# A change to a kernel

A Trainium2 kernel in raw Bass for eight cores. Each change is traced through the code before it is run; then its result is given, and at the end why.

## The inputs

From the reference program:

~~~python
kernel_name = 'mk_xattn_seq_d4_seqx_r4_e7bea6'
~~~

The reference program's inputs, by name, type and shape, before any split over the cores:

~~~text
x: float32 [8, 112, 256]
ctx_1024: float32 [8, 375, 256]
L0_xattn_sa_wq: float32 [256, 256]
L0_xattn_sa_bq: float32 [256]
L0_xattn_sa_wk: float32 [256, 256]
L0_xattn_sa_bk: float32 [256]
L0_xattn_sa_wv: float32 [256, 256]
L0_xattn_sa_bv: float32 [256]
L0_xattn_sa_wo: float32 [256, 256]
L0_xattn_sa_bo: float32 [256]
L0_xattn_ca_wq: float32 [256, 256]
L0_xattn_ca_bq: float32 [256]
L0_xattn_ca_wk: float32 [256, 256]
L0_xattn_ca_bk: float32 [256]
L0_xattn_ca_wv: float32 [256, 256]
L0_xattn_ca_bv: float32 [256]
L0_xattn_ca_wo: float32 [256, 256]
L0_xattn_ca_bo: float32 [256]
L0_xattn_ln1_g: float32 [256]
L0_xattn_ln1_b: float32 [256]
L0_xattn_ln2_g: float32 [256]
L0_xattn_ln2_b: float32 [256]
L0_xattn_ln3_g: float32 [256]
L0_xattn_ln3_b: float32 [256]
L0_xattn_router_w: float32 [256, 8]
L0_xattn_router_b: float32 [8]
L0_xattn_e_w1: float32 [8, 256, 1024]
L0_xattn_e_b1: float32 [8, 1024]
L0_xattn_e_w2: float32 [8, 1024, 256]
L0_xattn_e_b2: float32 [8, 256]
L1_xattn_ln1_g: float32 [256]
L1_xattn_ln1_b: float32 [256]
L1_xattn_ln2_g: float32 [256]
L1_xattn_ln2_b: float32 [256]
L1_xattn_ln3_g: float32 [256]
L1_xattn_ln3_b: float32 [256]
L1_xattn_a1_wq: float32 [256, 256]
L1_xattn_a1_wk: float32 [256, 256]
L1_xattn_a1_wv: float32 [256, 256]
L1_xattn_a1_wo: float32 [256, 256]
L1_xattn_a1_bo: float32 [256]
L1_xattn_a2_wq: float32 [256, 256]
L1_xattn_a2_wk: float32 [256, 256]
L1_xattn_a2_wv: float32 [256, 256]
L1_xattn_a2_wo: float32 [256, 256]
L1_xattn_a2_bo: float32 [256]
L1_xattn_ff_w1: float32 [256, 2048]
L1_xattn_ff_b1: float32 [2048]
L1_xattn_ff_w2: float32 [1024, 256]
L1_xattn_ff_b2: float32 [256]
L1_xattn_d_q1: float32 [1]
L1_xattn_d_k1: float32 [1]
L1_xattn_d_v1: float32 [1]
L1_xattn_d_w1: float32 [1]
L1_xattn_d_q2: float32 [1]
L1_xattn_d_k2: float32 [1]
L1_xattn_d_v2: float32 [1]
L1_xattn_d_w2: float32 [1]
L2_xattn_ln_g: float32 [256]
L2_xattn_ln_b: float32 [256]
L2_xattn_wq: float32 [256, 1024]
L2_xattn_bq: float32 [1024]
L2_xattn_wkv: float32 [256, 2048]
L2_xattn_bkv: float32 [2048]
L2_xattn_wo: float32 [1024, 256]
L2_xattn_bo: float32 [256]
L3_xattn_ln1_g: float32 [256]
L3_xattn_ln1_b: float32 [256]
L3_xattn_attn_qkv_w: float32 [768, 256]
L3_xattn_attn_qkv_b: float32 [768]
L3_xattn_attn_proj_w: float32 [256, 256]
L3_xattn_attn_proj_b: float32 [256]
L3_xattn_ln2_g: float32 [256]
L3_xattn_ln2_b: float32 [256]
L3_xattn_q_w: float32 [256, 256]
L3_xattn_q_b: float32 [256]
L3_xattn_k_w: float32 [256, 256]
L3_xattn_k_b: float32 [256]
L3_xattn_v_w: float32 [256, 256]
L3_xattn_v_b: float32 [256]
L3_xattn_ca_proj_w: float32 [256, 256]
L3_xattn_ca_proj_b: float32 [256]
L3_xattn_ln3_g: float32 [256]
L3_xattn_ln3_b: float32 [256]
L3_xattn_fc_w: float32 [1024, 256]
L3_xattn_fc_b: float32 [1024]
L3_xattn_proj_w: float32 [256, 1024]
L3_xattn_proj_b: float32 [256]
~~~

## The kernel

This version passes the check below. Parts that the changes do not touch are left out, as marked.

~~~python
from contextlib import ExitStack
import concourse.bass as bass
from concourse import mybir
F32 = mybir.dt.float32
BF16 = mybir.dt.bfloat16
F16 = mybir.dt.float16
U32 = mybir.dt.uint32
ALU = mybir.AluOpType
ACT = mybir.ActivationFunctionType
AX = mybir.AxisListType
NCORES = 8
T, D, M = 112, 256, 375
H = 16
HD, HD2 = D // H, 64
HT = 8
KT = D // 128
C, MC = 3, M // 3
E, FF = 8, 1024
FT = FF // 128
NG, GM = 2, FT // 2
MAGIC = 1.5 * 2.0 ** 23
EPS = 1e-5
NRING = 4
NP = 5
NT = 3
SLOTS = 4
HOME = [0, 1, 2, 3, "ff", "attn", 0, 1]
SLOT = KT * FF + FT * D
COLS = {}
# ... lines 30 to 44 left out
NCOL = sum(n for _, n in COLS.values())
ROWS = {name: i for i, name in enumerate([
# ... lines 47 to 49 left out
NROW = len(ROWS)
WEIGHTS = {
# ... lines 52 to 62 left out
    def __init__(self, name, kind, pre=None, res=None, quant=None, causal=False, cross=False, replace=False, **w):
        self.name, self.kind, self.pre, self.res = name, kind, pre, res
        self.quant, self.causal, self.cross, self.replace, self.w = quant, causal, cross, replace, w
        self.wide = kind == "wide"
        self.hd = HD2 if self.wide else HD
        self.per = 1 if cross else 4
        self.slots = H // self.per
        self.keys = M if cross else T
        self.chunk, self.chunks = (MC, C) if cross else (T, 1)
        self.halves = 2
# ... lines 73 to 78 left out
ROUTE = Layer("route", "route", pre=("L0_xattn_ln2_g", "L0_xattn_ln2_b"), replace=True)
L0LN = Layer("L0ln", "norm", pre=("L0_xattn_ln3_g", "L0_xattn_ln3_b"))
# ... lines 81 to 93 left out
L3CA = Layer("L3ca", "attn", pre=("L3_xattn_ln2_g", "L3_xattn_ln2_b"), res="L3_xattn_ca_proj_b", cross=True,
             q=("L3_xattn_q_w", 0), k=("L3_xattn_k_w", 0), v=("L3_xattn_v_w", 0), o=("L3_xattn_ca_proj_w", 0),
             bq=("L3_xattn_q_b", 0), bk=("L3_xattn_k_b", 0), bv=("L3_xattn_v_b", 0))
L3FF = Layer("L3ff", "gelu", pre=("L3_xattn_ln3_g", "L3_xattn_ln3_b"), res="L3_xattn_proj_b",
             w1=("L3_xattn_fc_w", 0), w2=("L3_xattn_proj_w", 0), b1=("L3_xattn_fc_b", 0))
LAYERS = [L0SA, L0CA, ROUTE, L0LN, L1A1, L1A2, L1FF, L2AT, L3SA, L3CA, L3FF]
BEFORE = {L.name: LAYERS[i - 1] for i, L in enumerate(LAYERS) if i}
SELF_ORDER = {
    "plain": "k0 q0 k1 s0 mx0 q1 s1 mx1 ex0 ex1 v s2 mx2 ve tp0 s3 mx3 rs0 te0 ex2 | tp1 av0 te1 ex3 | tp2 av1 te2 fin0 rs1 |"
             " tp3 av2 te3 tro0 | av3 |",
    "wide": "q0 q1 s0 mx0 q2 s1 mx1 ex0 q3 ex1 s2 mx2 tp0 s3 mx3 rs0 te0 ex2 | tp1 av0 te1 ex3 | tp2 av1 te2 fin0 rs1 |"
            " tp3 av2 te3 tro0 | av3 wh |",
    "quant": "k0 q0 v s0 mx0 s1 mx1 ve ex0 k1 q1 rc0 ex1 s2 mx2 sp0 rc1 s3 mx3 tp0 ex2 sp1 te0 | ex3 rc2 tp1 av0 sp2 te1 |"
             " rc3 tp2 av1 sp3 te2 fin0 | tp3 av2 te3 tro0 | av3 |",
}
def attention_steps(L, gap=(), after=(), fill=()):
    fill = list(fill)
# ... lines 111 to 131 left out
    else:
        for part in SELF_ORDER["wide" if L.wide else "quant" if L.quant else "plain"].split("|"):
            for word in part.split():
                kind = word.rstrip("0123456789")
                out.append((kind, L) + ((int(word[len(kind):]),) if len(kind) < len(word) else ()))
            out += fill.pop(0) if fill else []
    return out + [x for f in fill for x in f] + [("fin", L, 1), ("tro", L, 1)] + ([] if L.cross or L.wide else [("wh", L)]) + [("wo", L)]
def hidden_steps(L, gap=(), after=(), fill=()):
    fill = list(fill)
    out = [("ln", L)] + list(gap) + [("trx", L, 0), ("trx", L, 1), ("xb", L)] + list(after)
    for m in range(FT + 2):
        if m < FT:
            out += [("fg", L, m), ("fa", L, m)] if L.kind == "geglu" else [("fa", L, m)]
        if m >= 2:
            out.append(("f2", L, m - 2))
        if fill:
            out += fill.pop(0)
    return out + [("fx", L)]
def expert_steps(fill):
    out, groups = [], [(e, g) for e in range(E) for g in range(NG)]
    for i in range(len(groups) + 1):
# ... lines 153 to 163 left out
def context(L):
    keys = [[("kc", L, mt), ("kce", L, mt)] for mt in range(KT)]
    values = [[("vc", L, c), ("vce", L, c)] for c in range(C)]
    return keys, values
# ... lines 168 to 190 left out
RING = {"trx", "ctr", "q", "k", "v", "kc", "vc", "k2", "v2", "s", "tro", "wo", "fg", "fa", "eh", "bt", "rt1", "rt2", "rt3"}
EMPTIED_BY = {"v": "ve", "kc": "kce", "vc": "vce", "k2": "k2e", "v2": "v2e", "s": "ex"}
class Plan:
    def __init__(self):
        self.steps = network_steps()
        self.ring = self.order(lambda k, L: k in RING)
        self.slot = self.order(lambda k, L: k == "s")
        self.norm = self.order(lambda k, L: k in ("ln", "cl"))
        self.normed = self.order(lambda k, L: k == "ln")
        self.xb = self.order(lambda k, L: k == "xb")
        self.part = self.order(lambda k, L: k == "v2e" or k in ("ve", "kce", "vce") and not L.quant or k == "q" and L.cross and not L.quant)
        self.int = self.order(lambda k, L: k in ("q", "k", "ve", "kce", "vce") and bool(L.quant))
        self.raw_mask = self.order(lambda k, L: k == "k" and bool(L.quant))
        self.masked_q = self.order(lambda k, L: k == "qm")
        self.summed = self.order(lambda k, L: k == "rc")
        self.quant_max = self.order(lambda k, L: k == "mx" and bool(L.quant))
# ... lines 207 to 209 left out
                by = ("dve", "act") if not st[1].cross else ("act",)
                for eng in by:
                    counts[eng] += 1
                self.scaled[st[1].name, st[2]] = {eng: counts[eng] for eng in by}
        self.tp_act = self.order(lambda k, L: k == "te" and not L.quant)
        self.fin = self.order(lambda k, L: k == "fin")
        self.inverse = self.order(lambda k, L: k == "rs")
        self.y = self.order(lambda k, L: k in ("ew", "fx"))
        self.gate = self.order(lambda k, L: k == "fg")
    def order(self, wanted):
        out = {}
        for st in self.steps:
            if wanted(st[0], st[1]):
                out[self.key(st)] = len(out)
        return out
    @staticmethod
    def key(st):
        return (st[0], st[1].name if st[1] else "moe") + st[2:]
D_NAMES = ["L1_xattn_d_q1", "L1_xattn_d_k1", "L1_xattn_d_v1", "L1_xattn_d_w1",
           "L1_xattn_d_q2", "L1_xattn_d_k2", "L1_xattn_d_v2", "L1_xattn_d_w2"]
def network(nc, t, out):
    plan = Plan()
    steps, key_of = plan.steps, plan.key
    with ExitStack() as ctx:
        def sb(name, shape, dt=F32):
            return ctx.enter_context(nc.sbuf_tensor(name, shape, dt))
        def sem(name):
            return ctx.enter_context(nc.semaphore(name))
        def bank(name, dt=F32):
            return ctx.enter_context(nc.psum_tensor(name, [128, 512 if dt == F32 else 1024], dt))
        ident, ident16, identh = sb("ident", [128, 128]), sb("ident16", [128, 128], BF16), sb("identh", [128, 128], F16)
# ... lines 241 to 251 left out
        def col(name, i=0, n=1):
            return cols[:, COLS[name][0] + i:COLS[name][0] + i + n]
        def row(name):
            return rows[:, ROWS[name], :]
# ... lines 256 to 262 left out
        def span(buf, at, k, n):
            return buf[:, at:at + k * n].rearrange("p (k n) -> p k n", k=k)
# ... lines 265 to 277 left out
        LATE = [(2, L1_ATTN), (3, ["L2_xattn_wkv"]), ("ff", ["L1_xattn_ff_w1", "L1_xattn_ff_w2"]),
# ... lines 279 to 284 left out
                k, n = WEIGHTS[name][0] // 128, WEIGHTS[name][1]
                weight[name] = span(buf, at, k, n)
                at += k * n
        w_in = {name: sem("in_" + name) for name in weight}
        expert_in = [sem(f"expert_in{e}") for e in range(E)]
        x, xb, xn = sb("x", [T, D]), sb("xb", [T, D]), sb("xn", [T, D])
        hT = sb("hT", [128, KT, T])
        cT, ctok, cnT = sb("cT", [128, KT, M]), sb("ctok", [T, D]), sb("cnT", [128, KT, T])
        stats, mv, nrm = sb("stats", [T, 2, 6]), sb("mv", [T, 2, 2]), sb("nrm", [T, 2, 2])
        qT = sb("qT", [128, 8, T])
        qS = sb("q_split", [128, KT, 2, T], F16)
        qI = sb("q_int", [128, KT, T], BF16)
        raw = sb("raw", [128, 2, M])
# ... lines 298 to 307 left out
        P = sb("P", [128, NP, 4 * T])
        w2_low = sb("w2_low", [128, FT * D], F16)
        PT = sb("P_turned", [128, NT, 2 * 4 * T + 16], F16)
        PTI = PT[:].bitcast(BF16)
# ... lines 312 to 314 left out
        OT = sb("OT", [128, 8, T])
        hid = sb("hid", [128, 2, FT, T])
# ... lines 317 to 329 left out
        ring = [bank(f"ring{i}") for i in range(NRING)]
        TP = [bank(f"turned{i}") for i in range(2)]
        O = [bank(f"attn_out{i}") for i in range(2)]
        Y = O
        s = {n: sem(n) for n in [
            "ident_in", "cols_in", "half_in", "x_in", "ctx_in", "ctok_in", "rows_in", "route_in", "tables_done", "rows_done", "pad_done",
            "ring_full", "xb_done", "pool_chain", "dve_chain", "act_chain", "stat_done", "rstd_done", "xn_done", "ctok_normed",
            "part_done", "clipped", "int_done", "int_act", "q_masked", "max_done", "rq_done", "rc_done", "whole_max", "scaled_dve",
            "scaled_act", "tp_done", "tp_hi", "turned", "av_done",
            "inverse_done", "fin_done", "y_full", "y_free", "hid_split", "w2_high", "w2_split", "b1_high", "b1_split", "gate_full", "rt_max", "rt_exp", "rt_gap", "rt_w", "comb_done", "stored"]}
        ring_free = [sem(f"ring_free{i}") for i in range(NRING)]
        def ring_bank(key):
            return ring[plan.ring[key] % NRING]
        def ring_mark(key):
            return ring_free[plan.ring[key] % NRING]
        def wait_full(eng, key):
            eng.wait_ge(s["ring_full"], plan.ring[key] + 1)
        def wait_emptied(eng, key):
            u = plan.ring[key]
            eng.wait_ge(ring_free[u % NRING], u // NRING + 1)
        def wait_bank(eng, key):
            u = plan.ring[key]
            if u >= NRING:
                eng.wait_ge(ring_free[u % NRING], u // NRING)
        def wait_x(eng, L):
            if L is L0SA:
                eng.wait_ge(s["x_in"], 16)
            elif L is L0LN:
                eng.wait_ge(s["y_free"], plan.y["ew", "moe", E - 1] + 1)
            else:
                B = BEFORE[L.name]
                if B is L0LN:
                    eng.wait_ge(s["xn_done"], plan.normed["ln", B.name] + 1)
                elif "o" in B.w:
                    wait_emptied(eng, ("wo", B.name))
                else:
                    eng.wait_ge(s["y_free"], plan.y["fx", B.name] + 1)
        def wait_hT(eng, L, kind="trx"):
            for kt in range(KT):
                wait_emptied(eng, (kind, L.name, kt))
        def wait_weight(eng, w):
            eng.wait_ge(w_in[w[0]], 16)
        def wait_turned(eng, j):
            eng.wait_ge(s["turned"], j + 1)
        def wait_scaled(eng, L, n):
            for by, count in plan.scaled[L.name, n].items():
                eng.wait_ge(s["scaled_" + by], count)
        def wtile(w, kt, c0, n):
            return weight[w[0]][:, kt, w[1] + c0:w[1] + c0 + n]
        def parity(L):
            return LAYERS.index(L) % 2
        by_slot = {j: k for k, j in plan.slot.items()}
        def slot_before(j, back):
            return by_slot[j - back]
        layer_of = {L.name: L for L in LAYERS}
        def inv_delta(L, which):
            i = 4 * (L.quant - 1) + "qkvw".index(which)
            return dinv[:, i:i + 1]
        def raw_slot(key):
            return plan.int[key] % 2
        def wait_raw(eng, key):
            eng.wait_ge(s["int_done"], plan.int[key] - 1)
            done = sum(before[0] == "k" and v < plan.int[key] - 1 for before, v in plan.int.items())
            if done:
                eng.wait_ge(s["int_act"], done)
        def quant_source(st):
            kind, L = st[0], st[1]
            ringkey = ({"ve": "v", "kce": "kc", "vce": "vc"}.get(kind, kind), L.name) + st[2:]
            p, n = {"q": (128, T), "k": (128, T), "ve": (T, D), "kce": (128, M), "vce": (MC, D)}[kind]
            return ringkey, p, n, kind[0]
        def scores_in(L, n):
            return L.per * L.keys
        def load(sp, name):
            sp.dma_start(weight[name], t[name].rearrange("(k p) n -> p k n", p=128)).then_inc(w_in[name], 16)
        def load_expert(sp, e):
            for name, place in zip(("L0_xattn_e_w1", "L0_xattn_e_w2"), expert[e]):
                sp.dma_start(place, t[name][e].rearrange("(k p) n -> p k n", p=128)).then_inc(expert_in[e], 16)
        with nc.Block() as block:
            @block.sync
            def _(sp):
# ... lines 410 to 426 left out
                load(sp, "L0_xattn_router_w")
                sp.dma_start(ctok[:], t["ctx_1024"][0:T, :]).then_inc(s["ctok_in"], 16)
                sp.dma_start(iota[:], t["iota"]).then_inc(s["route_in"], 16)
                sp.dma_start(rb_row[:], t["L0_xattn_router_b"].rearrange("(o e) -> o e", o=1).to_broadcast([T, E])
# ... lines 431 to 436 left out
                for name in ("L3_xattn_k_w", "L3_xattn_v_w"):
                    load(sp, name)
                wait_full(sp, ("wo", "L0ca"))
                load_expert(sp, HOME.index("attn"))
                for e in range(SLOTS + 2, E):
                    sp.wait_ge(s["y_full"], plan.y["ew", "moe", HOME.index(HOME[e])] + 1)
                    load_expert(sp, e)
                for place, names in LATE:
                    last_use = E - 1 - HOME[::-1].index(place)
                    sp.wait_ge(s["y_full"], plan.y["ew", "moe", last_use] + 1)
                    for name in names:
                        load(sp, name)
                sp.wait_ge(s["y_free"], plan.y["fx", "L3ff"] + 1)
                sp.dma_start(out, x[:]).then_inc(s["stored"], 16)
                sp.wait_ge(s["stored"], 16)
            @block.tensor
            def _(pe):
                pe.wait_ge(s["ident_in"], 16)
                for st in steps:
                    kind, L, a, key = st[0], st[1], st[2:], key_of(st)
# ... lines 457 to 459 left out
                    if kind in ("trx", "ctr"):
                        src = ctok if kind == "ctr" else xn if L.pre else x
                        if kind == "ctr":
                            pe.wait_ge(s["ctok_normed"], 1)
                        elif L.pre:
                            pe.wait_ge(s["xn_done"], plan.normed["ln", L.name] + 1)
                        else:
                            wait_x(pe, L)
                        kt, = a
                        pe.transpose(to[:, 0:T], src[:, kt * 128:(kt + 1) * 128], ident[0:T, 0:T]).then_inc(s["ring_full"], 1)
                    elif kind in ("q", "k", "k2", "fg", "fa"):
                        m, = a
                        src = cnT if kind == "k2" else hT
                        w = L.w["w1" if kind[0] == "f" else kind[0]]
                        c0 = m * 128 + (FF if kind == "fg" else 0)
                        wait_weight(pe, w)
                        for i in range(2 if kind == "q" and L.wide else 1):
                            c = c0 + (m + i) * 128 if kind == "q" and L.wide else c0
                            for kt in range(KT):
                                wait_emptied(pe, ("ctr" if kind == "k2" else "trx", L.name, kt))
                                last = pe.matmul(to[:, i * T:(i + 1) * T], wtile(w, kt, c, 128), src[:, kt, :], start=kt == 0, stop=kt == KT - 1)
                        last.then_inc(s["ring_full"], 1)
                    elif kind in ("v", "v2"):
                        src, c0, n = (cnT, a[0] * D, D) if kind == "v2" else (hT, 0, D)
                        wait_weight(pe, L.w["v"])
                        for kt in range(KT):
                            wait_emptied(pe, ("ctr" if kind == "v2" else "trx", L.name, kt))
                            last = pe.matmul(to[0:T, 0:n], src[:, kt, :], wtile(L.w["v"], kt, c0, n),
                                             start=kt == 0, stop=kt == KT - 1)
                        last.then_inc(s["ring_full"], 1)
                    elif kind == "kc":
                        pe.wait_ge(s["ctx_in"], 16)
# ... lines 492 to 597 left out
                    elif kind == "tro":
                        half, = a
                        nk = 4 if L.wide else 1
                        pe.wait_ge(s["fin_done"], plan.fin["fin", L.name, half] + 1)
                        for i in range(nk):
                            last = pe.transpose(to[:, i * T:(i + 1) * T], Osb[:, half, i * 128:(i + 1) * 128], ident[0:T, 0:T])
                        last.then_inc(s["ring_full"], 1)
                    elif kind in ("wh", "wo"):
                        nk = 8 if L.wide else KT
                        key = ("wo", L.name)
                        half, to = int(kind == "wo"), ring_bank(key)
                        if kind == "wh":
                            wait_bank(pe, key)
                            wait_weight(pe, L.w["o"])
                        wait_emptied(pe, ("tro", L.name, half))
                        for kt in range(half * nk // 2, (half + 1) * nk // 2):
                            last = pe.matmul(to[0:T, 0:D], OT[:, kt, :], wtile(L.w["o"], kt, 0, D), start=kt == 0, stop=kt == nk - 1)
                        if half:
                            last.then_inc(s["ring_full"], 1)
                    elif kind == "f2":
                        m, = a
                        wait_emptied(pe, ("fa", L.name, m))
                        wait_weight(pe, L.w["w2"])
                        last = pe.matmul(Y[0][0:T, 0:D], hid[:, 0, m, :], wtile(L.w["w2"], m, 0, D), start=m == 0, stop=m == FT - 1)
                        if m == FT - 1:
                            last.then_inc(s["y_full"], 1)
                    elif kind == "eh":
                        e, g = a
                        at = e * FT + g * GM
                        pe.wait_ge(s["b1_split"], 1)
                        pe.matmul(to[:, 0:GM * T].rearrange("p (m n) -> p m n", m=GM), b1_parts[:],
                                  tile_rows[:, at:at + GM].unsqueeze(2).to_broadcast([128, GM, T]), start=True, stop=False)
                        pe.wait_ge(expert_in[e], 32)
                        wait_hT(pe, ROUTE)
                        for i in range(GM):
                            m = g * GM + i
                            for kt in range(KT):
                                last = pe.matmul(to[:, i * T:(i + 1) * T], expert[e][0][:, kt, m * 128:(m + 1) * 128],
                                                 hT[:, kt, :], start=False, stop=i == GM - 1 and kt == KT - 1)
                        last.then_inc(s["ring_full"], 1)
                    elif kind == "ey":
                        e, g = a
                        pe.wait_ge(s["hid_split"], e * NG + g + 1)
                        if g == 0 and e >= 2:
                            pe.wait_ge(s["y_free"], plan.y["ew", "moe", e - 2] + 1)
                        pe.wait_ge(s["w2_split"], e * NG + g + 1)
                        for m in range(g * GM, (g + 1) * GM):
# ... lines 645 to 652 left out
                    elif kind == "rt1":
                        wait_hT(pe, L)
                        wait_weight(pe, ("L0_xattn_router_w", 0))
                        for kt in range(KT):
                            last = pe.matmul(to[0:T, 0:E], hT[:, kt, :], router_w[:, kt, :], start=kt == 0, stop=kt == KT - 1)
                        last.then_inc(s["ring_full"], 1)
                    elif kind == "rt2":
                        pe.wait_ge(s["comb_done"], 1)
                        pe.transpose(to[0:E, 0:T], comb[:], ident[0:T, 0:T]).then_inc(s["ring_full"], 1)
                    elif kind == "rt3":
                        wait_emptied(pe, ("rt2", L.name))
                        pe.wait_ge(s["route_in"], 80)
                        pe.matmul(to[0:T, 0:D], cbT, eb2[:], start=True, stop=True).then_inc(s["ring_full"], 1)
            @block.scalar
            def _(act):
                act.wait_ge(s["pad_done"], 1)
                act.activation(touched[:], neghalf[:], ACT.Exp)
                for st in steps:
                    kind, L, a, key = st[0], st[1], st[2:], key_of(st)
                    if kind in RING and kind not in EMPTIED_BY:
                        frm = ring_bank(key)
                    if kind == "cols":
                        act.wait_ge(s["cols_in"], 16)
                    elif kind == "tables":
                        act.wait_ge(s["tables_done"], 1)
                    elif kind in ("ve", "kce", "vce") and L.quant:
                        ringkey, p, n, which = quant_source(st)
                        i = raw_slot(key)
                        wait_full(act, ringkey)
                        if plan.int[key] >= 2:
                            wait_raw(act, key)
                        act.activation(raw[0:p, i, 0:n], ring_bank(ringkey)[0:p, 0:n], ACT.Copy, bias=MAGIC,
                                       scale=inv_delta(L, which)[0:p]).then_inc(ring_mark(ringkey), 1)
                    elif kind == "k" and L.quant:
                        mt, = a
# ... lines 688 to 794 left out
                    elif kind == "rt2":
                        wait_full(act, key)
                        act.activation(cbT, frm[0:E, 0:T], ACT.Copy).then_inc(ring_mark(key), 1)
            @block.gpsimd
            def _(pool):
                chain = [0]
                def link(ins):
                    chain[0] += 1
                    ins.then_inc(s["pool_chain"], 1)
                    pool.wait_ge(s["pool_chain"], chain[0])
                pool.wait_ge(s["rows_in"], 16)
                link(pool.tensor_tensor(row("L0_xattn_ln1_b"), row("L0_xattn_ln1_b"), row("L0_xattn_ca_bo"), ALU.add))
                pool.wait_ge(s["pad_done"], 1)
                for st in steps:
                    kind, L, a, key = st[0], st[1], st[2:], key_of(st)
                    if kind == "cols":
                        pool.wait_ge(s["cols_in"], 16)
                    elif kind == "tables":
                        pool.wait_ge(s["tables_done"], 1)
                    elif kind == "xb" and L.replace:
                        pool.wait_ge(s["xn_done"], plan.normed["ln", L.name] + 1)
                        link(pool.tensor_tensor(xb[:], xn[:], row(L.pre[0]), ALU.mult))
                        pool.tensor_tensor(xb[:], xb[:], row(L.pre[1]), ALU.add).then_inc(s["xb_done"], 1)
                    elif kind == "xb":
                        if L.pre:
                            pool.wait_ge(s["xn_done"], plan.normed["ln", L.name] + 1)
                        else:
                            wait_x(pool, L)
                        pool.tensor_tensor(xb[:], x[:], row(L.res), ALU.add).then_inc(s["xb_done"], 1)
                    elif kind in ("ln", "cl"):
                        i = plan.norm[key]
                        pool.wait_ge(s["stat_done"], i + 1)
                        slot = kind == "cl"
                        pool.tensor_tensor(nrm[:, slot, 1:2], nrm[:, slot, 0:1], neghalf[0:T, :], ALU.pow).then_inc(s["rstd_done"], 1)
                    elif kind == "mx" and L.quant:
                        n, = a
                        j = plan.slot["s", L.name, n]
                        pool.wait_ge(s["whole_max"], plan.quant_max[key] + 1)
                        if j >= 4:
                            wait_emptied(pool, slot_before(j, 4))
                        pool.tensor_scalar(negm[:, j % 4, 0:L.per], negmax[:, j % 4, 0:L.per],
                                           dmul[0:T, 2 * (L.quant - 1):2 * L.quant - 1], None, ALU.mult).then_inc(s["max_done"], 1)
                    elif kind == "rc":
                        n, = a
                        j = plan.slot["s", L.name, n]
                        pool.wait_ge(s["rc_done"], plan.summed[key] + 1)
                        if plan.summed[key] >= 4:
                            before = slot_before(j, 4)
                            wait_scaled(pool, layer_of[before[1]], before[2])
                        pool.tensor_scalar(rq[:, j % 4, 0:L.per], rsum[:, j % 4, 0:L.per], inv_delta(L, "w")[0:T], None, ALU.mult
                                           ).then_inc(s["rq_done"], 1)
            @block.vector
            def _(dve):
                chain = [0]
                def link(ins):
                    chain[0] += 1
                    ins.then_inc(s["dve_chain"], 1)
                    dve.wait_ge(s["dve_chain"], chain[0])
                dve.memset(neghalf[:], -0.5)
                dve.memset(PT[:], 0.0).then_inc(s["pad_done"], 1)
                for st in steps:
# ... lines 856 to 860 left out
                    elif kind == "tables":
# ... lines 862 to 867 left out
                        at = COLS[L2AT.w["bk"][0]][0] + L2AT.w["bk"][1]
                        dve.tensor_tensor(wide_bias[:], cols[:, at:at + 8].unsqueeze(2).to_broadcast([128, 8, 2]),
                                          wide_masks.unsqueeze(1).to_broadcast([128, 8, 2]), ALU.mult)
                        dve.tensor_scalar(magic_masked[:], masks, -MAGIC, None, ALU.mult).then_inc(s["tables_done"], 1)
                    elif kind in ("ln", "cl"):
                        i, slot = plan.norm[key], kind == "cl"
                        src, dst = (ctok, ctok) if slot else (x, xn)
                        if slot:
                            dve.wait_ge(s["ctok_in"], 16)
                        else:
                            wait_x(dve, L)
                        link(dve.bn_stats(stats[:, slot, :], src[:]))
                        link(dve.bn_aggr(mv[:, slot, :], stats[:, slot, :]))
                        r = nrm[:, slot, :]
                        dve.tensor_scalar(r[:, 0:1], mv[:, slot, 1:2], EPS, None, ALU.add).then_inc(s["stat_done"], 1)
                        if slot:
                            continue
                        if L is L0LN:
                            dve.wait_ge(s["rows_in"], 16)
                            link(dve.scalar_tensor_tensor(xn[:], src[:], mv[:, slot, 0:1], row(L.pre[0]), ALU.subtract, ALU.mult))
                        dve.wait_ge(s["rstd_done"], i + 1)
                        if L is L0LN:
                            dve.scalar_tensor_tensor(x[:], xn[:], r[:, 1:2], row(L.pre[1]), ALU.mult, ALU.add).then_inc(s["xn_done"], 1)
                        else:
                            dve.tensor_scalar(dst[:], src[:], mv[:, slot, 0:1], r[:, 1:2], ALU.subtract, ALU.mult
                                              ).then_inc(s["xn_done"], 1)
                    elif kind == "cln":
                        i = plan.norm["cl", L.name]
                        dve.wait_ge(s["rstd_done"], i + 1)
                        dve.tensor_scalar(ctok[:], ctok[:], mv[:, 1, 0:1], nrm[:, 1, 1:2], ALU.subtract, ALU.mult
                                          ).then_inc(s["ctok_normed"], 1)
                    elif kind in ("trx", "ctr"):
                        kt, = a
                        wait_full(dve, key)
                        dst = (cnT if kind == "ctr" else hT)[:, kt, :]
                        if L.pre:
                            ins = dve.tensor_scalar(dst, frm[:, 0:T], col(L.pre[0], kt), col(L.pre[1], kt), ALU.mult, ALU.add)
                        else:
                            ins = dve.tensor_copy(dst, frm[:, 0:T])
                        ins.then_inc(ring_mark(key), 1)
                    elif kind in ("q", "k", "ve", "kce", "vce") and L.quant:
                        ringkey, p, n, which = quant_source(st)
                        r = raw[0:p, raw_slot(key), 0:n]
                        if kind in ("q", "k"):
# ... lines 912 to 914 left out
                            dve.tensor_scalar(r, ring_bank(ringkey)[0:p, 0:n], inv_delta(L, which)[0:p], MAGIC, ALU.mult, ALU.add
                                              ).then_inc(ring_mark(ringkey), 1)
                        wait_emptied(dve, ringkey)
                        dve.tensor_scalar(r, r, MAGIC - 128.0, MAGIC + 127.0, ALU.max, ALU.min).then_inc(s["clipped"], 1)
# ... lines 919 to 1034 left out
                    elif kind == "fin":
# ... lines 1036 to 1045 left out
                        else:
                            dve.wait_ge(s["inverse_done"], plan.inverse["rs", L.name, half] + 1)
                            dve.wait_ge(s["av_done"], last_slot + 1)
                            ins = dve.tensor_tensor(Osb[:, half, 0:w].rearrange("p (h d) -> p h d", h=nh),
                                                    src.rearrange("p (h d) -> p h d", h=nh),
                                                    rout[:, hs].unsqueeze(2).to_broadcast([T, nh, L.hd]), ALU.mult)
                        ins.then_inc(s["fin_done"], 1)
                    elif kind == "tro":
                        half, = a
# ... lines 1055 to 1061 left out
                                ins = dve.tensor_scalar(OT[:, half, :], frm[:, 0:T], bias, None, ALU.add)
                            else:
                                ins = dve.tensor_tensor(dst, src, bias.unsqueeze(2).to_broadcast([128, nk, T]), ALU.add)
                        else:
                            ins = dve.tensor_copy(dst, src)
                        ins.then_inc(ring_mark(key), 1)
                    elif kind == "wo":
                        wait_full(dve, key)
                        dve.wait_ge(s["xb_done"], plan.xb["xb", L.name] + 1)
                        dve.tensor_tensor(x[:], frm[0:T, 0:D], xb[:], ALU.add).then_inc(ring_mark(key), 1)
                    elif kind == "fx":
                        dve.wait_ge(s["y_full"], plan.y[key] + 1)
                        dve.wait_ge(s["xb_done"], plan.xb["xb", L.name] + 1)
                        dve.tensor_tensor(x[:], Y[0][0:T, 0:D], xb[:], ALU.add).then_inc(s["y_free"], 1)
                    elif kind == "fa" and L.kind == "geglu":
                        m, = a
                        wait_full(dve, key)
                        wait_emptied(dve, ("fg", L.name, m))
                        dve.scalar_tensor_tensor(hid[:, 0, m, :], frm[:, 0:T], col(L.w["b1"][0], m), gate[:, m % 2, :],
                                                 ALU.add, ALU.mult).then_inc(ring_mark(key), 1)
                    elif kind == "ws":
                        e, g = a
                        ms = slice(g * GM, (g + 1) * GM)
                        dve.wait_ge(s["w2_high"], e * NG + g + 1)
                        dve.tensor_tensor(w2_halves[e % 2][1][:, ms, :], expert[e][1][:, ms, :], w2_halves[e % 2][0][:, ms, :],
                                         ALU.subtract).then_inc(s["w2_split"], 1)
                    elif kind == "bt":
                        dve.wait_ge(s["b1_high"], 1)
                        dve.wait_ge(s["half_in"], 16 * 3)
                        dve.tensor_tensor(b1_parts[64:128, :], frm[64:128, 0:128], b1_parts[64:128, :], ALU.subtract
                                          ).then_inc(ring_mark(key), 1)
                        dve.tensor_tensor(tile_rows[:], identh[:, 0:64], identh[:, 64:128], ALU.add).then_inc(s["b1_split"], 1)
                    elif kind == "eh":
                        e, g = a
# ... lines 1096 to 1139 left out
_NAMES = ["L0_xattn_e_w1", "L0_xattn_e_w2", "L0_xattn_e_b2", "L0_xattn_router_b"]
def kernel(**inputs):
# ... lines 1142 to 1153 left out
    arrays["causal16"] = _np.tile(_np.where(_np.tri(T) > 0, 0.0, -1e30), (1, 4)).astype(bf16)
    arrays["iota"] = _np.tile(_np.arange(E, dtype=_np.float32), (T, 1))
    masks = (_np.arange(128)[:, None] // HD == _np.arange(HT)).astype(_np.float32)
    wide = (_np.arange(128)[:, None] // HD2 == _np.arange(2)).astype(_np.float32)
# ... lines 1158 to 1172 left out
    for name, a in list(arrays.items()) + list(per_core.items()):
# ... lines 1174 to 1177 left out
        aps[name] = nc.dram_tensor(f"in_{name}_dram", one.shape, mybir.dt.from_np(one.dtype), kind="ExternalInput").ap()
    out = nc.dram_tensor("out_dram", (T, D), F32, kind="ExternalOutput").ap()
# ... lines 1180 to 1183 left out
~~~

## The check

Each version is built for the chip and then run in the instruction-level simulator with its race detector on. The run must end, and the outputs must be finite and agree with the reference within bounds. A version can fail by a data race, a semaphore race, a deadlock, NaN or inf, wrong values, a read of memory that it has not written, or a refusal by the build. The simulator fills memory that was never written with NaN and refuses most reads of bytes that still belong to an earlier tile.

## Change 1, to the kernel above

~~~diff
--- before.py
+++ after.py
@@ -97,6 +97,7 @@
 L3FF = Layer("L3ff", "gelu", pre=("L3_xattn_ln3_g", "L3_xattn_ln3_b"), res="L3_xattn_proj_b",
              w1=("L3_xattn_fc_w", 0), w2=("L3_xattn_proj_w", 0), b1=("L3_xattn_fc_b", 0))
 LAYERS = [L0SA, L0CA, ROUTE, L0LN, L1A1, L1A2, L1FF, L2AT, L3SA, L3CA, L3FF]
+REPLACED = [LAYERS[i - 1] for i, L in enumerate(LAYERS) if L.replace]
 BEFORE = {L.name: LAYERS[i - 1] for i, L in enumerate(LAYERS) if i}
 SELF_ORDER = {
     "plain": "k0 q0 k1 s0 mx0 q1 s1 mx1 ex0 ex1 v s2 mx2 ve tp0 s3 mx3 rs0 te0 ex2 | tp1 av0 te1 ex3 | tp2 av1 te2 fin0 rs1 |"
@@ -135,11 +136,14 @@
                 kind = word.rstrip("0123456789")
                 out.append((kind, L) + ((int(word[len(kind):]),) if len(kind) < len(word) else ()))
             out += fill.pop(0) if fill else []
-    return out + [x for f in fill for x in f] + [("fin", L, 1), ("tro", L, 1)] + ([] if L.cross or L.wide else [("wh", L)]) + [("wo", L)]
+    out += [x for f in fill for x in f] + [("rx", L)] + ([] if L.cross or L.wide else [("wh", L)])
+    return out + [("fin", L, 1), ("tro", L, 1), ("wo", L)]
 def hidden_steps(L, gap=(), after=(), fill=()):
     fill = list(fill)
     out = [("ln", L)] + list(gap) + [("trx", L, 0), ("trx", L, 1), ("xb", L)] + list(after)
     for m in range(FT + 2):
+        if m == 2:
+            out.append(("rx", L))
         if m < FT:
             out += [("fg", L, m), ("fa", L, m)] if L.kind == "geglu" else [("fa", L, m)]
         if m >= 2:
@@ -197,6 +201,7 @@
         self.slot = self.order(lambda k, L: k == "s")
         self.norm = self.order(lambda k, L: k in ("ln", "cl"))
         self.normed = self.order(lambda k, L: k == "ln")
+        self.whole = self.order(lambda k, L: k == "xb" and L.replace)
         self.xb = self.order(lambda k, L: k == "xb")
         self.part = self.order(lambda k, L: k == "v2e" or k in ("ve", "kce", "vce") and not L.quant or k == "q" and L.cross and not L.quant)
         self.int = self.order(lambda k, L: k in ("q", "k", "ve", "kce", "vce") and bool(L.quant))
@@ -213,6 +218,7 @@
                 self.scaled[st[1].name, st[2]] = {eng: counts[eng] for eng in by}
         self.tp_act = self.order(lambda k, L: k == "te" and not L.quant)
         self.fin = self.order(lambda k, L: k == "fin")
+        self.copied = self.order(lambda k, L: k in ("wo", "fx") and L not in REPLACED)
         self.inverse = self.order(lambda k, L: k == "rs")
         self.y = self.order(lambda k, L: k in ("ew", "fx"))
         self.gate = self.order(lambda k, L: k == "fg")
@@ -288,6 +294,7 @@
         w_in = {name: sem("in_" + name) for name in weight}
         expert_in = [sem(f"expert_in{e}") for e in range(E)]
         x, xb, xn = sb("x", [T, D]), sb("xb", [T, D]), sb("xn", [T, D])
+        diag = sb("diag", [T, T])
         hT = sb("hT", [128, KT, T])
         cT, ctok, cnT = sb("cT", [128, KT, M]), sb("ctok", [T, D]), sb("cnT", [128, KT, T])
         stats, mv, nrm = sb("stats", [T, 2, 6]), sb("mv", [T, 2, 2]), sb("nrm", [T, 2, 2])
@@ -333,7 +340,7 @@
         Y = O
         s = {n: sem(n) for n in [
             "ident_in", "cols_in", "half_in", "x_in", "ctx_in", "ctok_in", "rows_in", "route_in", "tables_done", "rows_done", "pad_done",
-            "ring_full", "xb_done", "pool_chain", "dve_chain", "act_chain", "stat_done", "rstd_done", "xn_done", "ctok_normed",
+            "ring_full", "xb_done", "pool_chain", "dve_chain", "act_chain", "stat_done", "x_copied", "rstd_done", "xn_done", "xn_whole", "ctok_normed",
             "part_done", "clipped", "int_done", "int_act", "q_masked", "max_done", "rq_done", "rc_done", "whole_max", "scaled_dve",
             "scaled_act", "tp_done", "tp_hi", "turned", "av_done",
             "inverse_done", "fin_done", "y_full", "y_free", "hid_split", "w2_high", "w2_split", "b1_high", "b1_split", "gate_full", "rt_max", "rt_exp", "rt_gap", "rt_w", "comb_done", "stored"]}
@@ -352,18 +359,29 @@
             if u >= NRING:
                 eng.wait_ge(ring_free[u % NRING], u // NRING)
         def wait_x(eng, L):
+            B = BEFORE.get(L.name)
             if L is L0SA:
                 eng.wait_ge(s["x_in"], 16)
             elif L is L0LN:
                 eng.wait_ge(s["y_free"], plan.y["ew", "moe", E - 1] + 1)
+            elif B is L0LN:
+                eng.wait_ge(s["xn_done"], plan.normed["ln", B.name] + 1)
+            elif "o" in B.w:
+                wait_full(eng, ("wo", B.name))
             else:
-                B = BEFORE[L.name]
-                if B is L0LN:
-                    eng.wait_ge(s["xn_done"], plan.normed["ln", B.name] + 1)
-                elif "o" in B.w:
-                    wait_emptied(eng, ("wo", B.name))
-                else:
-                    eng.wait_ge(s["y_free"], plan.y["fx", B.name] + 1)
+                eng.wait_ge(s["y_full"], plan.y["fx", B.name] + 1)
+        def x_of(L):
+            B = BEFORE.get(L.name)
+            if B in (None, ROUTE, L0LN):
+                return x[:]
+            return (ring_bank(("wo", B.name)) if "o" in B.w else Y[0])[0:T, 0:D]
+        def wait_copied(eng, B):
+            eng.wait_ge(s["x_copied"], plan.copied["wo" if "o" in B.w else "fx", B.name] + 1)
+        def x_mark(L):
+            B = BEFORE[L.name]
+            if B in (ROUTE, L0LN):
+                return None
+            return ring_mark(("wo", B.name)) if "o" in B.w else s["y_free"]
         def wait_hT(eng, L, kind="trx"):
             for kt in range(KT):
                 wait_emptied(eng, (kind, L.name, kt))
@@ -447,6 +465,7 @@
                     for name in names:
                         load(sp, name)
                 sp.wait_ge(s["y_free"], plan.y["fx", "L3ff"] + 1)
+                wait_copied(sp, L3FF)
                 sp.dma_start(out, x[:]).then_inc(s["stored"], 16)
                 sp.wait_ge(s["stored"], 16)
             @block.tensor
@@ -466,7 +485,21 @@
                         else:
                             wait_x(pe, L)
                         kt, = a
-                        pe.transpose(to[:, 0:T], src[:, kt * 128:(kt + 1) * 128], ident[0:T, 0:T]).then_inc(s["ring_full"], 1)
+                        if kind == "trx" and L.pre:
+                            pe.matmul(to[:, 0:T], xn[:, kt * 128:(kt + 1) * 128], diag[:], start=True, stop=True
+                                      ).then_inc(s["ring_full"], 1)
+                        else:
+                            pe.transpose(to[:, 0:T], src[:, kt * 128:(kt + 1) * 128], ident[0:T, 0:T]).then_inc(s["ring_full"], 1)
+                    elif kind == "rx":
+                        pe.wait_ge(s["xb_done"], plan.xb["xb", L.name] + 1)
+                        if "o" in L.w:
+                            key = ("wo", L.name)
+                            opens = not (L.cross or L.wide)
+                            if opens:
+                                wait_bank(pe, key)
+                            pe.matmul(ring_bank(key)[0:T, 0:D], ident[0:T, 0:T], xb[:], start=opens, stop=False)
+                        else:
+                            pe.matmul(Y[0][0:T, 0:D], ident[0:T, 0:T], xb[:], start=True, stop=False)
                     elif kind in ("q", "k", "k2", "fg", "fa"):
                         m, = a
                         src = cnT if kind == "k2" else hT
@@ -611,14 +644,15 @@
                             wait_weight(pe, L.w["o"])
                         wait_emptied(pe, ("tro", L.name, half))
                         for kt in range(half * nk // 2, (half + 1) * nk // 2):
-                            last = pe.matmul(to[0:T, 0:D], OT[:, kt, :], wtile(L.w["o"], kt, 0, D), start=kt == 0, stop=kt == nk - 1)
+                            last = pe.matmul(to[0:T, 0:D], OT[:, kt, :], wtile(L.w["o"], kt, 0, D),
+                                             start=kt == 0 and (L.cross or L.wide), stop=kt == nk - 1)
                         if half:
                             last.then_inc(s["ring_full"], 1)
                     elif kind == "f2":
                         m, = a
                         wait_emptied(pe, ("fa", L.name, m))
                         wait_weight(pe, L.w["w2"])
-                        last = pe.matmul(Y[0][0:T, 0:D], hid[:, 0, m, :], wtile(L.w["w2"], m, 0, D), start=m == 0, stop=m == FT - 1)
+                        last = pe.matmul(Y[0][0:T, 0:D], hid[:, 0, m, :], wtile(L.w["w2"], m, 0, D), start=False, stop=m == FT - 1)
                         if m == FT - 1:
                             last.then_inc(s["y_full"], 1)
                     elif kind == "eh":
@@ -675,6 +709,17 @@
                         act.wait_ge(s["cols_in"], 16)
                     elif kind == "tables":
                         act.wait_ge(s["tables_done"], 1)
+                    elif kind == "trx" and L.pre and a[0] == 1:
+                        wait_full(act, key)
+                        act.activation(hT[:, 1, :], frm[:, 0:T], ACT.Identity, bias=col(L.pre[1], 1), scale=col(L.pre[0], 1)
+                                       ).then_inc(ring_mark(key), 1)
+                    elif kind == "wo" and L not in REPLACED:
+                        wait_full(act, key)
+                        act.activation(x[:], frm[0:T, 0:D], ACT.Copy).then_inc(s["x_copied"], 1)
+                    elif kind == "fx":
+                        act.wait_ge(s["y_full"], plan.y[key] + 1)
+                        cs = slice(D // 2, D) if L is L3FF else slice(0, D)
+                        act.activation(x[:, cs], Y[0][0:T, cs], ACT.Copy).then_inc(s["x_copied"], 1)
                     elif kind in ("ve", "kce", "vce") and L.quant:
                         ringkey, p, n, which = quant_source(st)
                         i = raw_slot(key)
@@ -812,12 +857,14 @@
                     elif kind == "tables":
                         pool.wait_ge(s["tables_done"], 1)
                     elif kind == "xb" and L.replace:
-                        pool.wait_ge(s["xn_done"], plan.normed["ln", L.name] + 1)
+                        pool.wait_ge(s["xn_whole"], plan.whole["xb", L.name] + 1)
                         link(pool.tensor_tensor(xb[:], xn[:], row(L.pre[0]), ALU.mult))
                         pool.tensor_tensor(xb[:], xb[:], row(L.pre[1]), ALU.add).then_inc(s["xb_done"], 1)
                     elif kind == "xb":
                         if L.pre:
                             pool.wait_ge(s["xn_done"], plan.normed["ln", L.name] + 1)
+                            if x_mark(L):
+                                wait_copied(pool, BEFORE[L.name])
                         else:
                             wait_x(pool, L)
                         pool.tensor_tensor(xb[:], x[:], row(L.res), ALU.add).then_inc(s["xb_done"], 1)
@@ -871,26 +918,31 @@
                         dve.tensor_scalar(magic_masked[:], masks, -MAGIC, None, ALU.mult).then_inc(s["tables_done"], 1)
                     elif kind in ("ln", "cl"):
                         i, slot = plan.norm[key], kind == "cl"
-                        src, dst = (ctok, ctok) if slot else (x, xn)
                         if slot:
                             dve.wait_ge(s["ctok_in"], 16)
+                            src = ctok[:]
                         else:
                             wait_x(dve, L)
-                        link(dve.bn_stats(stats[:, slot, :], src[:]))
+                            src = x_of(L)
+                        link(dve.bn_stats(stats[:, slot, :], src))
                         link(dve.bn_aggr(mv[:, slot, :], stats[:, slot, :]))
-                        r = nrm[:, slot, :]
-                        dve.tensor_scalar(r[:, 0:1], mv[:, slot, 1:2], EPS, None, ALU.add).then_inc(s["stat_done"], 1)
+                        dve.tensor_scalar(nrm[:, slot, 0:1], mv[:, slot, 1:2], EPS, None, ALU.add).then_inc(s["stat_done"], 1)
                         if slot:
                             continue
+                        mean, rstd = mv[:, 0, 0:1], nrm[:, 0, 1:2]
                         if L is L0LN:
                             dve.wait_ge(s["rows_in"], 16)
-                            link(dve.scalar_tensor_tensor(xn[:], src[:], mv[:, slot, 0:1], row(L.pre[0]), ALU.subtract, ALU.mult))
+                            dve.scalar_tensor_tensor(xn[:], src, mean, row(L.pre[0]), ALU.subtract, ALU.mult)
+                            dve.wait_ge(s["rstd_done"], i + 1)
+                            dve.scalar_tensor_tensor(x[:], xn[:], rstd, row(L.pre[1]), ALU.mult, ALU.add).then_inc(s["xn_done"], 1)
+                            continue
+                        if x_mark(L) and BEFORE[L.name] not in REPLACED:
+                            wait_copied(dve, BEFORE[L.name])
+                        ins = dve.tensor_scalar(xn[:], src, mean, None, ALU.subtract)
+                        if x_mark(L):
+                            ins.then_inc(x_mark(L), 1)
                         dve.wait_ge(s["rstd_done"], i + 1)
-                        if L is L0LN:
-                            dve.scalar_tensor_tensor(x[:], xn[:], r[:, 1:2], row(L.pre[1]), ALU.mult, ALU.add).then_inc(s["xn_done"], 1)
-                        else:
-                            dve.tensor_scalar(dst[:], src[:], mv[:, slot, 0:1], r[:, 1:2], ALU.subtract, ALU.mult
-                                              ).then_inc(s["xn_done"], 1)
+                        dve.tensor_scalar(diag[:], ident[0:T, 0:T], rstd, None, ALU.mult).then_inc(s["xn_done"], 1)
                     elif kind == "cln":
                         i = plan.norm["cl", L.name]
                         dve.wait_ge(s["rstd_done"], i + 1)
@@ -898,6 +950,8 @@
                                           ).then_inc(s["ctok_normed"], 1)
                     elif kind in ("trx", "ctr"):
                         kt, = a
+                        if kind == "trx" and L.pre and kt == 1:
+                            continue
                         wait_full(dve, key)
                         dst = (cnT if kind == "ctr" else hT)[:, kt, :]
                         if L.pre:
@@ -1065,14 +1119,11 @@
                         else:
                             ins = dve.tensor_copy(dst, src)
                         ins.then_inc(ring_mark(key), 1)
-                    elif kind == "wo":
-                        wait_full(dve, key)
-                        dve.wait_ge(s["xb_done"], plan.xb["xb", L.name] + 1)
-                        dve.tensor_tensor(x[:], frm[0:T, 0:D], xb[:], ALU.add).then_inc(ring_mark(key), 1)
-                    elif kind == "fx":
+                    elif kind == "xb" and L.replace:
+                        dve.tensor_scalar(xn[:], xn[:], nrm[:, 0, 1:2], None, ALU.mult).then_inc(s["xn_whole"], 1)
+                    elif kind == "fx" and L is L3FF:
                         dve.wait_ge(s["y_full"], plan.y[key] + 1)
-                        dve.wait_ge(s["xb_done"], plan.xb["xb", L.name] + 1)
-                        dve.tensor_tensor(x[:], Y[0][0:T, 0:D], xb[:], ALU.add).then_inc(s["y_free"], 1)
+                        dve.tensor_copy(x[:, 0:D // 2], Y[0][0:T, 0:D // 2]).then_inc(s["y_free"], 1)
                     elif kind == "fa" and L.kind == "geglu":
                         m, = a
                         wait_full(dve, key)
~~~

### Trace

1. The hunks in order:
   - `REPLACED` lists the layers in front of `replace` layers.
   - `attention_steps` adds `rx` and moves `wh` ahead of `fin`/`tro` 1. `hidden_steps` puts `rx` at m == 2.
   - `Plan` gains `whole` and `copied`. New SBUF `diag` [112,112] takes 448 B per partition. New semaphores are `x_copied` and `xn_whole`.
   - `wait_x` now waits on `ring_full` or `y_full`. `x_of`, `wait_copied` and `x_mark` are new. The final store also waits for the copy.
   - PE: `trx` with `pre` becomes a matmul of `xn` with `diag`. `rx` adds `xb` through the identity. The start flags of `wh`/`wo`/`f2` change.
   - ACT: takes over `trx` 1 and the copies of `wo`/`fx` to `x`.
   - Pool: the replace `xb` waits on `xn_whole`. The plain `xb` waits for the copy.
   - DVE: `ln` is rewritten and loses a `link`, `trx` 1 is skipped, the `wo`/`fx` adds are removed, and the in-place `xn` scaling is new.

2. Do the accumulation groups still open exactly once? For a plain or quant layer, `rx` uses `start=opens` True, `wh` (kt 0) has start False, and `wo` (kt 1) stops. For a wide layer, `wh` stands in `SELF_ORDER`, so kt 0 starts, `rx` adds with start False, and `wo` takes kt 4 to 7. The cross order of `wh` is left out (attention_steps). For a hidden layer, `rx` at m = 2 starts and `f2` 0 to 7 add. Each visible group opens once.

3. Can `wh`, now ahead of `tro` 1, stall on its bank? Let `wo` have ring index u. Without fill, the plain order gives tro1 = u-1, tro0 = u-2, s3 = u-3, s2 = u-4. `wait_bank` needs u-4 emptied, which is `ex2`, and ACT reaches that without help from `tro` 1. `rx` needs `xb_done`; the pool's `xb` needs `xn_done` and the earlier `x_copied`, and neither depends on this `wo`. No cycle appears in these lines.

4. Is the `diag` matmul right? out[d, t] = sum over s of xn[s, d] * diag[s, t] = xn[t, d] * rstd[t], with K = 112 and M = 128: the normalized transpose. Operands are fp32 from SBUF and the output is PSUM. `diag` is written before `xn_done`, on which PE waits. The centred `xn` comes from an earlier DVE instruction, and the later increment covers it on a strict FIFO queue, much as `pad_done` covers `neghalf`. The values hold.

5. Does `x_mark(L)` meet a missing key for L0SA? `BEFORE[L.name]` has no entry for it. Its constructor is left out. The first pool link adds `ca_bo` to `ln1_b`, which fits a first layer without `pre` and an L0ca that replaces. Such a layer has no `ln`, and its `xb` takes `wait_x`. The visible evidence points away from this fault.

6. The copies: for a non-replaced predecessor, ACT reads the `wo` bank after `ring_full`, and DVE's `bn_stats` reads the same bank after the same count. `wait_copied(dve, ...)` comes only after the statistics. For L3ff, ACT reads columns 128 to 255 of `Y[0]` while DVE reads 0 to 127. The Trainium skill's PSUM page says that two engines on one bank and quadrant collide even on two reads. Nothing orders these two, so this is a possible bank conflict. Whether the detector reports a pair of reads is not shown.

7. L0ln: the removed line was `link(dve.scalar_tensor_tensor(xn[:], ...))`. It incremented `dve_chain` and waited for that increment. Now the instruction carries no increment. Next stands `dve.wait_ge(s["rstd_done"], i + 1)`, and then `scalar_tensor_tensor(x[:], xn[:], rstd, ...)` reads all of `xn`.

8. Does the wait on `rstd_done` stand in for the link? Its chain starts at `tensor_scalar(nrm[:, slot, 0:1], ...).then_inc(s["stat_done"], 1)`, issued before the `xn` write. The pool waits for `stat_done` i+1, computes the power and increments `rstd_done`. With i as L0ln's index, all of that can finish while the write of the 256 columns of `xn` is in flight. So the wait says nothing about that write. DVE's queue is in order, but the skill's VectorE page states that the DRAIN does not make a same-engine read after write safe, and that a semaphore is needed. The surrounding code agrees: `bn_stats` and `bn_aggr` are linked, and the quant clip waits for its own earlier increment. The write and the read of `xn` are unordered on every schedule.

9. The in-place scaling at a replace `xb`: `dve.tensor_scalar(xn[:], xn[:], ...)` overwrites both halves. DVE previously waited for `trx` 0 and 1; now kt == 1 does `continue`, so only `trx` 0's `ring_full` has been seen. PE's `trx` 1 reads `xn[:, 128:256]`, and only ACT waits for it. If `xb` follows `trx` 1 directly, as in `hidden_steps`, a second race exists. The positions for L0ca and ROUTE lie in left-out lines (attention_steps, network_steps), so this stays possible. The read of the centred `xn` itself is ordered, through PE's wait on `xn_done` and DVE's wait on `trx` 0.

10. Are other reuses safe? The next layer's pool write of `xb` waits for `x_copied` of the predecessor, whose full group includes the `rx` read. The copies write `x` on ACT. The next copy comes after the next `xb` read, since its group contains `rx`, which waited for `xb_done`. The new ACT Identity reads PSUM and writes `hT` in SBUF with [128,1] scale and bias, which is legal. `hT` half 1 is awaited through the same ring mark.

11. Weighing: the sums, the groups and the visible semaphore counts hold. The unlinked `xn` in L0ln has no closing line and is met on every schedule. The possible overwrite of `xn` under `trx` 1 and the shared-bank reads fall into the same class. The forecast is a data race, reported by the detector before values are compared; the residual doubt is whether it tracks hazards within DVE, which the kernel's own links suggest it does.

Verdict before the run: it fails with a data race (chance of passing: 14 in 100).

### Result

The version failed with a data race.

~~~text
RaceCondition: Single-core race (core 0)
WRITE(xn) without proper synchronization with prior op READ(xn) which is PE instruction #101, but this WRITE is only synchronized with PE instructions through #100.
Prior Instruction I-299 :  PE Matmult wait:S[xn_done]>=1 out=[dt.float32@ring0_set:[[512, 128], [1, 112]]] in=[dt.float32@diag_set:[[112, 112], [1, 112]], dt.float32@xn_set+128:[[256, 112], [1, 128]]] start_tensor_calc=True stop_tensor_calc=True tile_size=(128, 128) tile_position=(0, 0)  update:S[ring_full]++1
Current Instruction I-3395 : DVE TensorScalarPtr out=[dt.float32@xn_set:[[256, 112], [1, 256]]] in=[dt.float32@xn_set:[[256, 112], [1, 256]], dt.float32@nrm_set+1:[[4, 112], [1, 1]]] op0=AluOpType.mult reverse0=False op1=AluOpType.bypass reverse1=False apply_transpose=False is_tensor_scalar_addr=False is_scalar_tensor_tensor=False is_tensor_tensor_scan=False negate_second_output=False  update:S[xn_whole]++1
~~~

## Trying a fix

Step 9 found this: I-299 is `trx` 1 reading `xn_set+128` as PE #101, while DVE's I-3395 is ordered only through #100. DVE must wait for `trx` 1's `ring_full` before scaling. The lost link of steps 7 and 8, likewise a missing order on `xn`, is restored.

~~~diff
--- before.py
+++ after.py
@@ -933,5 +933,5 @@
                         if L is L0LN:
                             dve.wait_ge(s["rows_in"], 16)
-                            dve.scalar_tensor_tensor(xn[:], src, mean, row(L.pre[0]), ALU.subtract, ALU.mult)
+                            link(dve.scalar_tensor_tensor(xn[:], src, mean, row(L.pre[0]), ALU.subtract, ALU.mult))
                             dve.wait_ge(s["rstd_done"], i + 1)
                             dve.scalar_tensor_tensor(x[:], xn[:], rstd, row(L.pre[1]), ALU.mult, ALU.add).then_inc(s["xn_done"], 1)
@@ -1121,4 +1121,5 @@
                         ins.then_inc(ring_mark(key), 1)
                     elif kind == "xb" and L.replace:
+                        wait_full(dve, ("trx", L.name, 1))
                         dve.tensor_scalar(xn[:], xn[:], nrm[:, 0, 1:2], None, ALU.mult).then_inc(s["xn_whole"], 1)
                     elif kind == "fx" and L is L3FF:
~~~

The new wait follows PE's last transposing read of `xn` and, through `xn_done`, the centring write. PE's `trx` 1 waits for nothing that the scaling produces, so a deadlock is unlikely. The link closes the read of `xn` in L0ln and keeps its own count. What remains is the left-out cross order, where `rx` joins an accumulation group, and the concurrent PSUM reads of step 6, should the detector count them. Chance of passing: 77 in 100.

The patched version failed with a data race.

~~~text
PsumBankConflict: PSUM bank conflict (core 0): Activation READ(ring2) and the earlier DVE READ(ring2) both use PSUM bank 2, partitions 0-31, and nothing orders them: the earlier instruction is DVE instruction #238 and engine Activation is only synchronized with DVE instructions through #237. Two engines may not access one 2048-byte PSUM bank within the same 32-partition quadrant at the same time, reads included and whether or not their bytes overlap (here partitions 0-111 on DVE and 0-111 on Activation): the bank is one single-ported RAM per partition and the hardware does not arbitrate. On trn2 the NEFF runs to completion and NRT reports TRAINIUM_NC_ERROR_TYPE_PSUM_COLLISION (NRT_EXEC_COMPLETED_WITH_ERR, code 1004), a colliding read can return corrupted data and a colliding Activation or DVE write is mostly dropped; measured for every pairing of a PE write, an Activation read or write and a DVE read or write in one block, clean across quadrants and across banks. Order the two with a semaphore wait, or put them on different banks. (neuron-cc's scheduler fences such pairs, in a pass c
~~~

### A second try, on top of the first

The run no longer reports `xn`; the first fault is gone and the one suspected in step 6 now shows. On core 0, Activation reads `ring2` ordered with DVE only through #237, while DVE #238 reads the same bank. In a non-replaced layer both the ACT copy of `wo` and the next layer's `bn_stats` start from one `ring_full` count; #238 is likely that `bn_stats`. `wait_copied` stands only before the later subtraction. Change 1 set this off by reading PSUM through `x_of`. The two engines must take turns. Moving `wait_copied` ahead of `bn_stats` does this without giving ACT a new wait. After `fx`, `Y[0]` has the same slip, and the same line closes it. In L3FF both half copies follow one `y_full`, so DVE must wait for ACT's copy there too.

~~~diff
--- before.py
+++ after.py
@@ -924,4 +924,6 @@
                         else:
                             wait_x(dve, L)
+                            if x_mark(L) and BEFORE[L.name] not in REPLACED:
+                                wait_copied(dve, BEFORE[L.name])
                             src = x_of(L)
                         link(dve.bn_stats(stats[:, slot, :], src))
@@ -937,6 +939,4 @@
                             dve.scalar_tensor_tensor(x[:], xn[:], rstd, row(L.pre[1]), ALU.mult, ALU.add).then_inc(s["xn_done"], 1)
                             continue
-                        if x_mark(L) and BEFORE[L.name] not in REPLACED:
-                            wait_copied(dve, BEFORE[L.name])
                         ins = dve.tensor_scalar(xn[:], src, mean, None, ALU.subtract)
                         if x_mark(L):
@@ -1125,4 +1125,5 @@
                     elif kind == "fx" and L is L3FF:
                         dve.wait_ge(s["y_full"], plan.y[key] + 1)
+                        wait_copied(dve, L3FF)
                         dve.tensor_copy(x[:, 0:D // 2], Y[0][0:T, 0:D // 2]).then_inc(s["y_free"], 1)
                     elif kind == "fa" and L.kind == "geglu":
~~~

Each ACT copy now ends before DVE touches the same bank, and the mark that frees the bank still follows DVE's subtraction. ACT's copy needs only `ring_full` or `y_full`, so the earlier wait should add no cycle, and no count changes. `trx` 0 and `trx` 1 use different ring banks. The remaining risk is an unprinted pair on one bank, or wrong sums in the left-out cross order. Chance of passing: 80 in 100.

The patched version passed the check.

The pass bears out the four ordering edits of the two tries together: the `xn` overwrite is closed, and ACT and DVE take turns on the banks of `wo` and `Y[0]`. The link in L0ln and the wait in L3ff were never tested alone, so neither is proven needed. That `bn_stats` was #238 stays an inference. The patch cures both reported faults; where the layer before is copied by ACT, it gives up statistics taken ahead of that copy, and Pool's power now starts after it. It was not run on a chip.

## Why change 1 failed

The rule is the first message's: a write must be ordered after another engine's earlier read. The passing kernel never scaled `xn` in place; its next writer was a later `ln`, behind DVE's own waits for both transposes. Those waits came with emptying the two ring banks, and `if kind == "trx" and L.pre and kt == 1: continue` took the second away.

The second message adds the PSUM rule: two engines must be ordered on one bank within a 32-partition quadrant, even when both only read. Before the change DVE alone read the `wo` bank and `Y[0]` at `fx`; the statistics then read `x` in SBUF.

The Trainium skill's page "Trainium Architecture — The Big Picture" calls unsynchronised concurrent access to the same memory a real hazard. On a chip `trx` 1 could read values already scaled and apply the factor twice (not run).

The trace in hindsight. Step 9 found the first reported pair but left it possible, because the placement of `xb` is in left-out lines; the first result settles that doubt. Steps 7, 8 and 11 led with another fault, which no message names. The patched version restores that `link`, so the runs do not settle whether its absence alone fails.

Step 6 is borne out by the second run on its rule and on its doubt whether the detector reports a pair of reads. It noted that `wait_copied` comes only after the statistics, yet named only the L3ff pair as a conflict; the run reported `ring2`. The L3ff pair itself appears in no message.

Step 10 is false: "The next layer's pool write of `xb` waits for `x_copied`" fails for replacing layers, which wait for `xn_whole`, and after L0ln. Steps 2, 5 and 9 rested partly on left-out lines.

To carry over. When a consumer of one transpose moves to another engine, list every later write to that transpose's source, by the old engine or ordered only through it, since its wait on the transpose went with it; an in-place rescale added in the same change is the first place to look. Where two engines then read one PSUM bank within the same 32-partition quadrant, order those reads too.
